# A change to a kernel

A Trainium2 kernel in raw Bass. Each change is traced through the code before it is run; then its result is given, and at the end why.

## The inputs

From the reference program:

~~~python
kernel_name = 'mk_flamingo_gated_d1_seqx_r4_3ddd8d'
~~~

The reference program's inputs, by name, type and shape:

~~~text
x: float32 [4, 512, 512]
ctx_2048: float32 [4, 1601, 512]
g_xattn: float32 [1]
g_ffn: float32 [1]
L0_ffn_w_gate: float32 [1408, 512]
L0_ffn_w_up: float32 [1408, 512]
L0_ffn_w_down: float32 [512, 1408]
L0_ffn_up_reorder_index: int32 [512]
L0_ffn_down_reorder_index: int32 [1408]
~~~

## The kernel

This version passes the check below. Parts that the changes do not touch are left out, as marked.

~~~python
import concourse.bass as bass
from concourse import mybir
from contextlib import ExitStack
def flamingo_gated_block(nc, x_d, ctx_d, gx_d, gf_d, wg_d, wu_d, wd_d, didx_d, out_d):
    nc.disable_value_cache = True
    f32, f16, bf16, i32 = mybir.dt.float32, mybir.dt.float16, mybir.dt.bfloat16, mybir.dt.int32
    ALU = mybir.AluOpType
    ACT = mybir.ActivationFunctionType
    AX = mybir.AxisListType
    B, S, D = x_d.shape
    SK = ctx_d.shape[1]
    I = wg_d.shape[0]
    P = 128
    H = 16
    HD = D // H
    SCALE = HD ** -0.5
    MASKED = -10000.0
    QT = S // P
    NG, GH = 4, 4
    GALL = B * NG
    NEAR = SK - S
    NT = (SK + P - 1) // P
    KT = [(P * t, min(P, SK - P * t)) for t in range(NT)]
    Q0 = [max(0, P * t - NEAR) for t in range(NT)]
    DT = NEAR // P
    BAND = P - NEAR % P
    VW = HD + 1
    ST = 3 * HD + 1
    IT = I // P
    DC = D // P
    GC = 4
    CW = I // GC
    FP8_MAX = 448.0
    EXP_BITS = 0x7F800000
    MIN_EXP, ROUND = 2.0 ** -6, 1.5 * 2.0 ** 20
    NEG = -1.0e30
    EPS = 1e-5
    NP = 6
    LAG = 2
    NR = 4
    NJ = 2 * IT + DC
    PAIRS = GH // 2
    STEPS = PAIRS * NT
    SPB = NG * STEPS
    K_CUT = 8 * P
    assert IT * P == I and DT + QT == NT - 1
    chunks = []
    for hp in range(PAIRS):
        for qt in range(QT):
            end = NEAR + P * (qt + 1)
            for c in range((end + 511) // 512):
                chunks.append((hp, qt, c, 512 * c, min(512 * c + 512, end)))
    CH = len(chunks)
    assert CH == STEPS
    AHEAD = 6
    def max_job_at(at):
        gg, j = divmod(at + AHEAD, STEPS)
        return (gg + 1, j) if gg + 1 < GALL else None
    STAGE_AT, SUMS_AT, SUF_AT, FINISH_AT, MT_AT = {5: 1, 7: 2, 13: 0}, 7, 11, STEPS - AHEAD, 23
    PARTS = (1, 2, 0)
    LAST = GALL * STEPS
    TILES = B * QT
    TILE_STEPS = 27
    def tile_base(n):
        return STEPS * (n + NG) + 9 if n < TILES - QT else LAST + 7 + 13 * (n - TILES + QT)
    END = tile_base(TILES - 1) + TILE_STEPS
    def tiles_at(at):
        return [(n, at - tile_base(n)) for n in range(TILES) if 0 <= at - tile_base(n) < TILE_STEPS]
    def before_in_set(n):
        return n - 1 if n < TILES - QT else n - 2
    ROWS_AT, UP_AT, HIDDEN_AT, DOWN_AT = 5, (7, 9, 11, 13), 23, 25
    def weight_base(j):
        return 1 + 7 * j if j < DC else 1 + 7 * DC + 3 * (j - DC)
    def weight_turn_at(j):
        return weight_base(j) + (6 if j < DC else 4)
    def turned_at(at):
        pp, rest = divmod(at - 4, NT)
        return pp - 1 if rest == 0 and 1 <= pp <= GALL * PAIRS else None
    number, order, dve_count, act_count = {}, [], {}, {}
    def numbered(*job):
        number[job] = len(number)
        order.append(job)
        if job[0] not in ("weight", "shift", "rows", "hidden"):
            dve_count[job] = len(dve_count) + 1
        if job[0] in ("weight", "shift", "rows", "hidden") or job[0] == "up" and job[1] < TILES - QT:
            act_count[job] = len(act_count) + 1
    for part in PARTS:
# ... lines 88 to 91 left out
    for part in PARTS:
        numbered("stage", 1, part)
    for j in range(AHEAD):
        numbered("max", 1, j)
    for at in range(END):
        gg, u = divmod(at, STEPS)
        if gg + 2 < GALL and u in STAGE_AT:
            numbered("stage", gg + 2, STAGE_AT[u])
        if turned_at(at) is not None:
            numbered("turn", turned_at(at))
        if gg < GALL and u == SUF_AT:
            numbered("suf", gg)
        if max_job_at(at) is not None:
            numbered("max", *max_job_at(at))
        if gg + 1 < GALL and u == MT_AT:
            numbered("shift", gg + 1)
        for n, k in tiles_at(at):
            if k == ROWS_AT:
                numbered("rows", n)
            if k in UP_AT:
                numbered("up", n, UP_AT.index(k))
            if k == HIDDEN_AT:
                numbered("hidden", n)
# ... lines 115 to 119 left out
    with ExitStack() as ctx:
        def sb(name, shape, dt=f32):
            return ctx.enter_context(nc.sbuf_tensor(name, shape, dt))
        def sem(name):
            return ctx.enter_context(nc.semaphore(name))
# ... lines 125 to 141 left out
        xs = sb("xs", [P, 3, QT, D])
# ... lines 143 to 154 left out
        stat = sb("stat", [P, QT, 6])
        mv, mvf = sb("mv", [P, QT, 2]), sb("mvf", [P, QT, 2])
        ve = sb("ve", [P, QT])
        rstd, rstdf = sb("rstd", [P, QT]), sb("rstdf", [P, QT])
# ... lines 159 to 180 left out
        def tile_set(n):
            return 1 if n >= TILES - QT and n % 2 == 0 else 0
        def rows_of(n):
            e = tile_set(n)
            return (t_v[e][:, 0:D], t_v[e][:, D:2 * D], t_m[e][:, 0:D], t_q[e][:, 0:D],
                    t_T[e][:, 0:D].rearrange("p (c n) -> p c n", c=DC))
        def weight_job(j):
            if j < DC:
                return (t_g[0], t_u[0])[j % 2], (t_m[0], t_v[0])[j % 2], (t_q[0], t_T[0])[j % 2]
            i, half_of = (j - DC) % NR // 2, slice((j - DC) % 2 * D, (j - DC) % 2 * D + D)
            return (t_g[0], t_u[0])[i][:, half_of], (t_m[0], t_v[0])[i][:, half_of], (t_q[0], t_T[0])[j % 2][:, 0:D]
        ps = ctx.enter_context(nc.psum_tensor("ps", [P, 8, 512], f32))
        def bank16(n, dt):
            return ps[:, n, :].bitcast(dt)
        def bank(job):
            return 4 + 2 * (number[job] % 2)
        def slot(job):
            return ps[:, bank(job):bank(job) + 2, :].rearrange("p a b -> p (a b)")
# ... lines 199 to 204 left out
        x_in, ksrc_in, vf_in = [sem(f"x_in{t}") for t in range(QT)], sem("ksrc_in"), [sem(f"vf_in{t}") for t in range(NT)]
        var_ready, rstd_ready, varf_ready, rstdf_ready = sem("var_ready"), sem("rstd_ready"), sem("varf_ready"), sem("rstdf_ready")
        dve_free, act_free = sem("dve_free"), sem("act_free")
        xl_ready, st_mm, hi_done = sem("xl_ready"), sem("st_mm"), sem("hi_done")
# ... lines 209 to 222 left out
        STK = 6 * 16
        def unit(gg, u, j):
            return 2 * (gg * STEPS + u) + j
        def load_x(sp, b):
            for qt in range(QT):
                if b >= 3:
                    sp.wait_ge(out_st[qt], 16 * (b - 2))
                sp.dma_start(xs[:, b % 3, qt, :], x_d[b, qt * P:(qt + 1) * P, :]).then_inc(x_in[qt], 16)
        def load_keys(sp, gg):
            b, g = divmod(gg, NG)
            if gg >= 1:
                sp.wait_ge(st_mm, 3 * gg - 1)
            cols = slice(g * P, (g + 1) * P)
            n = (NT - 1) * P
            sp.dma_start(ksrc[:, 0:NT - 1, :], ctx_d[b, 0:n, cols].rearrange("(t p) d -> p t d", p=P)).then_inc(ksrc_in, 16)
            sp.dma_start(ksrc[0:SK - n, NT - 1, :], ctx_d[b, n:SK, cols]).then_inc(ksrc_in, 16)
        def load_values(sp, b, t):
            k0, kn = KT[t]
            if b >= 1:
                last = unit(b * NG - 1, STEPS - NT + t, 1)
                sp.wait_ge(pv_done, last + 1)
            elif t == NT - 1:
                sp.wait_ge(tail_zero, 1)
            sp.dma_start(vf[0:kn, t, :, 0:HD], ctx_d[b, k0:k0 + kn, :].rearrange("p (h d) -> p h d", h=H)).then_inc(vf_in[t], 16)
        def load_down(sp, o):
            if o >= 2:
                sp.wait_ge(wq_ready, o - 1)
            sp.dma_start(weight_job(o)[0], wd_d[o * P:(o + 1) * P, :]).then_inc(wdn_in[o], 16)
        def put_heads(sp, gg, i):
            s = gg % 2
            if gg >= 2:
                sp.wait_ge(qk_mm, unit(gg - 2, i * NT + NT - 1, 1) + 1)
            for r in (2 * i, 2 * i + 1):
                rows = slice(HD * r, HD * r + HD)
                for part in range(3):
                    sp.dma_start(kst[s][HD * part:HD * part + HD, r, :], (kTh, kTl, kTh)[part][rows, s, :]).then_inc(stk[s][r], 16)
                    sp.dma_start(qst[s][HD * part:HD * part + HD, r, :], (qTh, qTh, qTl)[part][rows, s, :]).then_inc(stk[s][r], 16)
        def put_shift(sp, gg):
            sp.wait_ge(act_free, act_count["shift", gg])
            sp.dma_start(qst[gg % 2][ST - 1:ST, :, :], mrow[:, :]).then_inc(mrow_in[gg % 2], 16)
        def put_out(sp, n):
            b, qt = divmod(n, QT)
            sp.wait_ge(y_done, n + 1)
            sp.dma_start(out_d[b, qt * P:(qt + 1) * P, :], xs[:, b % 3, qt, :]).then_inc(out_st[qt], 16)
        @block.sync
        def _(sp):
# ... lines 269 to 274 left out
            for t in range(3):
                load_values(sp, 0, t)
            sp.wait_ge(dve_free, dve_count["stage", 0, 0])
            for i in range(PAIRS):
                put_heads(sp, 0, i)
            for t in range(3, NT):
                load_values(sp, 0, t)
            put_shift(sp, 0)
            for o in range(2):
                load_down(sp, o)
            load_keys(sp, 2)
            sp.wait_ge(dve_free, dve_count["stage", 1, 0])
            for i in range(PAIRS):
                put_heads(sp, 1, i)
            for gg in range(GALL):
                b, g = divmod(gg, NG)
                if gg == 0:
                    load_down(sp, 2)
                    load_down(sp, 3)
                if g == 1 and b + 1 < B:
                    load_x(sp, b + 1)
                if gg + 3 < GALL:
                    load_keys(sp, gg + 3)
                if gg >= NG + 1:
                    put_out(sp, gg - NG - 1)
                if gg + 2 < GALL:
                    sp.wait_ge(dve_free, dve_count["stage", gg + 2, 0])
                    put_heads(sp, gg + 2, 0)
                if g == NG - 1 and b + 1 < B:
                    for t in range(8):
                        load_values(sp, b + 1, t)
                if gg + 1 < GALL:
                    put_shift(sp, gg + 1)
                if g == NG - 1 and b + 1 < B:
                    load_values(sp, b + 1, 8)
                    load_values(sp, b + 1, 9)
                if gg + 2 < GALL:
                    put_heads(sp, gg + 2, 1)
                if g == NG - 1 and b + 1 < B:
                    for t in range(10, NT):
                        load_values(sp, b + 1, t)
            for n in range(GALL - NG - 1, TILES):
                put_out(sp, n)
            for qt in range(QT):
                sp.wait_ge(out_st[qt], 16 * B)
        def gather_rows(pool, j):
            i = (j - DC) % NR
            pool.wait_ge(wq_ready, j - NR + 1 if j >= DC + NR else DC - 1 + (j >= DC + 2))
            nc.gpsimd.indirect_dma_start(
                out=weight_job(j)[0], out_offset=None, in_=(wg_d if j % 2 == 0 else wu_d)[:, :],
                in_offset=bass.IndirectOffsetOnAxis(ap=idx[:, (j - DC) // 2:(j - DC) // 2 + 1], axis=0)).then_inc(wrow_in[i], 16)
        def weight_quant(pool, j):
            rows, m, q = weight_job(j)
            pool.wait_ge(w_added, j + 1)
            if j >= 2:
                pool.wait_ge(wT_mm, j - 1)
            nc.gpsimd.tensor_tensor(q, rows, m, ALU.subtract).then_inc(wq_ready, 1)
        def round_rows(pool, n):
            _, v, m, q, _ = rows_of(n)
            pool.wait_ge(qx_added, n + 1)
            if n >= 1:
                pool.wait_ge(qtT_mm, before_in_set(n) + 1)
            nc.gpsimd.tensor_tensor(q, v, m, ALU.subtract).then_inc(qx_ready, 1)
        def gate_up(pool, n, c):
            e, cols = tile_set(n), slice(c * CW, (c + 1) * CW)
            if n < TILES - QT:
                pool.wait_ge(act_free, act_count["up", n, c])
                nc.gpsimd.tensor_tensor(t_u[e][:, cols], t_u[e][:, cols], wsb[:, I + c * CW:I + (c + 1) * CW],
                                        ALU.mult).then_inc(gated, 1)
                pool.wait_ge(gated, GC * n + c + 1)
            pool.wait_ge(dve_free, dve_count["up", n, c])
            nc.gpsimd.tensor_tensor(t_u[e][:, cols], t_u[e][:, cols], t_g[e][:, cols], ALU.mult).then_inc(gu_ready, 1)
        def round_hidden(pool, n):
            e = tile_set(n)
            pool.wait_ge(qt_added, n + 1)
            pool.wait_ge(qxT_mm, n + 1)
            nc.gpsimd.tensor_tensor(t_q[e], t_v[e], t_m[e], ALU.subtract).then_inc(qt_ready, 1)
        def add_hidden(pool, n):
            b, qt = divmod(n, QT)
            pool.wait_ge(dve_free, dve_count["down", n])
            nc.gpsimd.tensor_tensor(xs[:, b % 3, qt, :], xs[:, b % 3, qt, :], t_g[tile_set(n)][:, 0:D], ALU.add).then_inc(y_done, 1)
        def add_update(pool, pp):
            b, h = pp // (NG * PAIRS), 2 * (pp % (NG * PAIRS))
            cols = slice(h * HD, (h + 2) * HD)
            pool.wait_ge(upd_ready, pp + 1)
            nc.gpsimd.tensor_tensor(xs[:, b % 3, :, cols], xs[:, b % 3, :, cols],
                                    upd[:, :, :, :].rearrange("p t h d -> p t (h d)"), ALU.add).then_inc(xs_done, 1)
        def row_std(pool, b):
            pool.wait_ge(var_ready, b + 1)
            nc.gpsimd.tensor_tensor(rstd[:, :], ve[:, :], half[:, :], ALU.pow).then_inc(rstd_ready, 1)
        def out_row_std(pool, b):
            pool.wait_ge(varf_ready, b + 1)
            nc.gpsimd.tensor_tensor(rstdf[:, :], ve[:, :], half[:, :], ALU.pow).then_inc(rstdf_ready, 1)
        def value_sums(pool, gg):
            b, g = divmod(gg, NG)
            heads = slice(GH * g, GH * g + GH)
            if g == 0:
                for t in range(NT - 3, NT):
                    pool.wait_ge(vf_in[t], 16 * (b + 1))
            if gg >= 1:
                pool.wait_ge(suf_mm, gg)
            nc.gpsimd.tensor_copy(vsum[:, 2, :, :], vf[:, NT - 1, heads, 0:HD]).then_inc(vsum_ready, 1)
            nc.gpsimd.tensor_tensor(vsum[:, 1, :, :], vf[:, NT - 2, heads, 0:HD], vf[:, NT - 1, heads, 0:HD], ALU.add).then_inc(vsum_ready, 1)
            pool.wait_ge(vsum_ready, 3 * gg + 2)
            nc.gpsimd.tensor_tensor(vsum[:, 0, :, :], vf[:, NT - 3, heads, 0:HD], vsum[:, 1, :, :], ALU.add).then_inc(vsum_ready, 1)
        def masked_count(pool, gg):
            pool.wait_ge(w_done, gg + 1)
            nc.gpsimd.tensor_tensor(cw[:, gg % 2, :, :], w[:, gg % 2, :, :], count[:, :].unsqueeze(2).broadcast_to([P, QT, GH]),
                                    ALU.mult).then_inc(cw_ready, 1)
        @block.gpsimd
        def _(pool):
# ... lines 386 to 406 left out
            nc.gpsimd.tensor_copy(idb[:, :], idf[:, :]).then_inc(consts, 1)
            nc.gpsimd.memset(vf[:, :, :, HD:VW], 1.0).then_inc(vones_in, 1)
            pool.wait_ge(consts, 15)
            pool.wait_ge(vones_in, 1)
            nc.gpsimd.memset(vf[64:P, NT - 1, :, 0:HD], 0.0).then_inc(tail_zero, 1)
            pool.wait_ge(tail_zero, 1)
            nc.gpsimd.memset(kst[0][ST - 1:ST, :, :], 1.0).then_inc(ones_in[0], 1)
            pool.wait_ge(ones_in[0], 1)
            row_std(pool, 0)
            masked_count(pool, 0)
            pool.wait_ge(idx_in, 16)
            for at in range(END):
                gg, u = divmod(at, STEPS)
                if turned_at(at) is not None:
                    add_update(pool, turned_at(at))
                if at >= NG * STEPS and gg % NG == 0 and u == 6:
                    out_row_std(pool, gg // NG - 1)
                if gg < GALL - NG and gg % NG == 1 and u == 18:
                    row_std(pool, gg // NG + 1)
                if gg + 1 < GALL and u == MT_AT:
                    masked_count(pool, gg + 1)
                if gg < GALL and u == SUMS_AT:
                    value_sums(pool, gg)
                for n, k in tiles_at(at):
                    if k == 4:
                        round_rows(pool, n)
                    if k - 1 in UP_AT:
                        gate_up(pool, n, UP_AT.index(k - 1))
                    if k == 21:
                        round_hidden(pool, n)
                    if k == DOWN_AT:
                        add_hidden(pool, n)
                for j in range(NJ):
# ... lines 440 to 447 left out
        def weight_scale(act, j):
            rows = weight_job(j)[0]
            act.wait_ge(wscale_ready, j + 1)
            nc.scalar.activation(rows, rows, ACT.Copy, scale=wsc[:, j % 2, 2:3]).then_inc(wrow_used, 1)
            if j >= 1:
                act.wait_ge(wT_mm, j)
            nc.scalar.activation(diag[:, :], idf[:, :], ACT.Copy, scale=wsc[:, j % 2, 1:2]).then_inc(diag_ready, 1)
        def weight_keep(act, j):
# ... lines 456 to 458 left out
            if j >= DC:
# ... lines 460 to 462 left out
                nc.scalar.copy(wsb[:, c0 + t * P:c0 + (t + 1) * P], scales).then_inc(act_free, 1)
            else:
                nc.scalar.copy(wdn[:, 0:8, j * P:(j + 1) * P], bank16(n, bf16).rearrange("p (c n) -> p c n", c=8))
                nc.scalar.copy(wdn[:, 8:IT, j * P:(j + 1) * P],
                               bank16(n + 1, bf16)[:, 0:(IT - 8) * P].rearrange("p (c n) -> p c n", n=P))
                nc.scalar.copy(wdb[:, j * P:(j + 1) * P], scales).then_inc(act_free, 1)
        def stage_cols(part):
            return ((0, S), (0, K_CUT), (K_CUT, SK))[part]
        def stage_high(act, gg, part):
            c0, c1 = stage_cols(part)
            act.wait_ge(st_mm, 3 * gg + PARTS.index(part) + 1)
            if gg >= 2 and part == PARTS[0]:
                for r in range(GH):
                    act.wait_ge(stk[gg % 2][r], (gg // 2) * STK)
            to = (qTh, kTh, kTh)[part]
            nc.scalar.copy(to[:, gg % 2, c0:c1], slot(("stage", gg, part))[:, 0:c1 - c0]).then_inc(hi_done, 1)
        def norm_cols(act, gg):
            b, g = divmod(gg, NG)
            act.wait_ge(nmr_ready, b + 1)
            if gg >= 1:
                act.wait_ge(st_mm, 3 * gg)
            for qt in range(QT):
                nc.scalar.activation(xlg[:, qt, :], xs[:, b % 3, qt, g * P:(g + 1) * P], ACT.Identity, bias=nmr[:, qt:qt + 1],
                                     scale=rstd[:, qt:qt + 1]).then_inc(xl_ready, 1)
        def shift_copy(act, gg):
            act.wait_ge(mT_mm, gg + 1)
            if gg >= 1:
                act.wait_ge(mrow_in[(gg - 1) % 2], ((gg - 1) // 2 + 1) * 16)
            nc.scalar.copy(mrow[:, :], slot(("shift", gg)).bitcast(f16)[0:GH, 0:S]).then_inc(act_free, 1)
        def masked_weight(act, gg):
            act.wait_ge(m_ready, gg + 1)
            if gg >= 2:
                act.wait_ge(dve_free, dve_count["suf", gg - 2])
                act.wait_ge(cw_ready, gg - 1)
            nc.scalar.activation(w[:, gg % 2, :, :], m16[:, gg % 2, :, :], ACT.Exp, bias=cneg[:, 0:1],
                                 scale=SCALE).then_inc(w_done, 1)
        def out_copy(act, pp):
            act.wait_ge(pv_done, 2 * (pp + 1) * NT)
            if pp >= 1:
                act.wait_ge(o_tr, pp)
            nc.scalar.copy(oT[0:64 + VW, :], ps[0:64 + VW, 2 + pp % 2, :]).then_inc(o_ev, 1)
        def exps(act, gg, u):
            t = u % NT
            kn, q0 = KT[t][1], Q0[t]
            for j in range(2):
                n = unit(gg, u, j)
                act.wait_ge(qk_mm, n + 1)
                if n >= NP:
                    act.wait_ge(pv_done, n - NP + 1)
                nc.scalar.activation(pr[0:kn, n % NP, q0:S], ps[0:kn, j, q0:S], ACT.Exp, scale=SCALE).then_inc(ex_done, 1)
        def norm_rows(act, n):
            b, qt = divmod(n, QT)
            act.wait_ge(nmrf_ready, b + 1)
            if n >= 1:
                act.wait_ge(qt_ready, before_in_set(n) + 1)
            if n == 0:
                act.wait_ge(wq_ready, NJ)
            nc.scalar.activation(rows_of(n)[0], xs[:, b % 3, qt, :], ACT.Identity, bias=nmrf[:, qt:qt + 1],
                                 scale=rstdf[:, qt:qt + 1]).then_inc(rows_normed, 1)
        def scale_rows(act, n):
            xc, v = rows_of(n)[0:2]
            act.wait_ge(rscale_ready, n + 1)
            nc.scalar.activation(v, xc, ACT.Copy, scale=scs[:, n % QT, 2:3]).then_inc(rows_scaled, 1)
        def turn_rows(act, n):
            act.wait_ge(qxT_mm, n + 1)
            if n >= 1:
                act.wait_ge(dn_mm, before_in_set(n) + 1)
            nc.scalar.copy(rows_of(n)[4], bank16(bank(("rows", n)), bf16)[:, 0:D].rearrange("p (c n) -> p c n", c=DC)).then_inc(act_free, 1)
        def take_up(act, n, c):
            act.wait_ge(gu_mm, GC * n + c + 1)
            if n >= 1 and c == 0:
                act.wait_ge(v_ready, GC * (before_in_set(n) + 1))
            nc.scalar.activation(t_u[tile_set(n)][:, c * CW:(c + 1) * CW], ps[:, bank(("up", n, c)) + 1, 0:CW], ACT.Copy,
                                 scale=scs[:, n % QT, 3:4]).then_inc(act_free, 1)
        def bend_gate(act, n, c):
            e, cols = tile_set(n), slice(c * CW, (c + 1) * CW)
            act.wait_ge(dve_free, dve_count["up", n, c])
            nc.scalar.activation(t_v[e][:, cols], t_g[e][:, cols], ACT.Tanh, scale=0.5).then_inc(th_done, 1)
        def scale_hidden(act, n):
            v = t_v[tile_set(n)]
            act.wait_ge(hscale_ready, n + 1)
            nc.scalar.activation(v, v, ACT.Copy, scale=scs[:, n % QT, 6:7]).then_inc(hidden_scaled, 1)
        def turn_hidden(act, n):
            to = t_T[tile_set(n)].rearrange("p (c n) -> p c n", c=IT)
            k = bank(("hidden", n))
            act.wait_ge(qtT_mm, n + 1)
            nc.scalar.copy(to[:, 0:8, :], bank16(k, bf16).rearrange("p (c n) -> p c n", c=8))
            nc.scalar.copy(to[:, 8:IT, :],
                           bank16(k + 1, bf16)[:, 0:(IT - 8) * P].rearrange("p (c n) -> p c n", n=P)).then_inc(act_free, 1)
        @block.scalar
        def _(act):
            act.wait_ge(consts, 15)
            act.wait_ge(gate_mm, 1)
            nc.scalar.activation(tg[:, :], ps[:, 0, 0:2], ACT.Tanh).then_inc(gate_th, 1)
            stage_high(act, 0, 1)
            norm_cols(act, 0)
            stage_high(act, 0, 2)
            stage_high(act, 0, 0)
            norm_cols(act, 1)
            shift_copy(act, 0)
            masked_weight(act, 0)
            for part in PARTS:
                stage_high(act, 1, part)
            norm_cols(act, 2)
            for at in range(END):
                gg, u = divmod(at, STEPS)
                if gg + 2 < GALL and u in STAGE_AT:
                    stage_high(act, gg + 2, STAGE_AT[u])
                if gg < GALL:
                    exps(act, gg, u)
                if turned_at(at + 2) is not None:
                    out_copy(act, turned_at(at + 2))
                if gg + 1 < GALL and u == MT_AT:
                    shift_copy(act, gg + 1)
                    masked_weight(act, gg + 1)
                if u == MT_AT + 2 and gg + 3 < GALL:
                    norm_cols(act, gg + 3)
                for n, k in tiles_at(at):
                    if k == 0:
                        norm_rows(act, n)
                    if k == 2:
                        scale_rows(act, n)
                    if k == ROWS_AT:
                        turn_rows(act, n)
                    if k in UP_AT and n < TILES - QT:
                        take_up(act, n, UP_AT.index(k))
                    if k - 1 in UP_AT:
                        bend_gate(act, n, UP_AT.index(k - 1))
                    if k == 17:
                        scale_hidden(act, n)
                    if k == HIDDEN_AT:
                        turn_hidden(act, n)
# ... lines 595 to 599 left out
        def free_slot(pe, job):
            if number[job] < 2:
                return
            before = order[number[job] - 2]
            if before in dve_count:
                pe.wait_ge(dve_free, dve_count[before])
            if before in act_count:
                pe.wait_ge(act_free, act_count[before])
        def stage_turn(pe, gg, part):
            job = ("stage", gg, part)
            free_slot(pe, job)
            to = slot(job)
            if part == 0:
                pe.wait_ge(xl_ready, QT * (gg + 1))
                for qt in range(QT):
                    last = nc.tensor.transpose(to[:, qt * P:(qt + 1) * P], xlg[:, qt, :], idf[:, :])
            else:
                if part == 1:
                    pe.wait_ge(ksrc_in, 32 * (gg + 1))
                c0, c1 = stage_cols(part)
                for t in range(NT):
                    k0, kn = KT[t]
                    if c0 <= k0 < c1:
                        last = nc.tensor.transpose(to[:, k0 - c0:k0 - c0 + kn], ksrc[0:kn, t, :], idf[0:kn, 0:kn])
            last.then_inc(st_mm, 1)
        def max_turn(pe, gg, j):
            job = ("max", gg, j)
            hp, qt, c, k0, k1 = chunks[j]
            free_slot(pe, job)
            if j == 0:
                pe.wait_ge(hi_done, 3 * gg + 3)
            d0 = NEAR + P * qt
            lo, hi = max(k0, d0), min(k1, d0 + P)
            for i in range(2):
                rows = slice(HD * (2 * hp + i), HD * (2 * hp + i + 1))
                last = nc.tensor.matmul(slot(job)[:, 512 * i:512 * i + k1 - k0], qTh[rows, gg % 2, qt * P:(qt + 1) * P],
                                        kTh[rows, gg % 2, k0:k1], start=True, stop=(hi <= lo))
            if hi > lo:
                for i in range(2):
                    last = nc.tensor.matmul(slot(job)[:, 512 * i + lo - k0:512 * i + hi - k0], maskT[:, :],
                                            idb[:, lo - d0:hi - d0], start=False, stop=True)
            last.then_inc(mx_mm, 1)
        def shift_turn(pe, gg):
            job = ("shift", gg)
            free_slot(pe, job)
            pe.wait_ge(m_ready, gg + 1)
            for qt in range(QT):
                last = nc.tensor.transpose(slot(job).bitcast(f16)[0:GH, qt * P:(qt + 1) * P], m16[:, gg % 2, qt, :], idh[:, :])
            last.then_inc(mT_mm, 1)
        def suffix_turn(pe, gg):
            job = ("suf", gg)
# ... lines 651 to 659 left out
            last = nc.tensor.matmul(slot(job)[:, 0:S], later[:, 1, :], vf[:, DT + 1:DT + 1 + QT, heads, 0:HD], start=False, stop=True)
            last.then_inc(suf_mm, 1)
        def out_turn(pe, pp):
            job = ("turn", pp)
            free_slot(pe, job)
            pe.wait_ge(o_ev, pp + 1)
            n = 64 + VW
            for qt in range(QT):
                last = nc.tensor.transpose(slot(job)[:, qt * n:(qt + 1) * n], oT[0:n, qt * P:(qt + 1) * P], idf[0:n, 0:n])
            last.then_inc(o_tr, 1)
        def scores(pe, gg, u):
            i, t = divmod(u, NT)
# ... lines 672 to 678 left out
            for j in range(2):
# ... lines 680 to 687 left out
                if t >= DT:
                    m0 = NEAR % P if t == DT else 0
                    n_m = min(P - m0, S - q0)
                    for a, e in halves:
                        last = nc.tensor.matmul(ps[a:e, j, q0:q0 + n_m], idb[:, a:e], maskT[:, m0:m0 + n_m], start=False, stop=True)
                last.then_inc(qk_mm, 1)
        def values(pe, gg, u):
            i, t = divmod(u, NT)
# ... lines 696 to 710 left out
        def rows_turn(pe, n):
            job, q = ("rows", n), rows_of(n)[3]
            free_slot(pe, job)
            pe.wait_ge(qx_ready, n + 1)
            for c in range(DC):
                last = nc.tensor.transpose(bank16(bank(job), bf16)[:, c * P:(c + 1) * P], q[:, c * P:(c + 1) * P], idb[:, :])
            last.then_inc(qxT_mm, 1)
        def up_turn(pe, n, c):
            job, qxT = ("up", n, c), rows_of(n)[4]
# ... lines 720 to 724 left out
            for side in range(2):
                for k in range(DC):
                    last = nc.tensor.matmul(ps[:, bank(job) + side, 0:CW], qxT[:, k, :],
                                            wgu[:, k, side * I + c * CW:side * I + (c + 1) * CW],
                                            start=(k == 0), stop=(k == DC - 1))
            last.then_inc(gu_mm, 1)
        def hidden_turn(pe, n):
            job, q = ("hidden", n), t_q[tile_set(n)]
            free_slot(pe, job)
            pe.wait_ge(qt_ready, n + 1)
            for c in range(IT):
                last = nc.tensor.transpose(bank16(bank(job) + c // 8, bf16)[:, (c % 8) * P:(c % 8 + 1) * P],
                                           q[:, c * P:(c + 1) * P], idb[:, :])
            last.then_inc(qtT_mm, 1)
        def down_turn(pe, n):
            job, qtT = ("down", n), t_T[tile_set(n)].rearrange("p (c n) -> p c n", c=IT)
            free_slot(pe, job)
            pe.wait_ge(act_free, act_count["hidden", n])
            for c in range(IT):
                last = nc.tensor.matmul(ps[:, bank(job), :], qtT[:, c, :], wdn[:, c, :], start=(c == 0), stop=(c == IT - 1))
            last.then_inc(dn_mm, 1)
        def weight_turn(pe, j):
            job, q = ("weight", j), weight_job(j)[2]
            free_slot(pe, job)
            pe.wait_ge(wq_ready, j + 1)
            n = bank(job)
            quant = (q.rearrange("p (c n) -> p c n", c=DC) if j >= DC else q.rearrange("p (n c) -> p c n", c=IT))
            for c in range(DC if j >= DC else IT):
                nc.tensor.transpose(bank16(n + c // 8, bf16)[:, (c % 8) * P:(c % 8 + 1) * P], quant[:, c, :], idb[:, :])
            pe.wait_ge(diag_ready, j + 1)
            nc.tensor.matmul(ps[:, n + 1, 512 - P:512], onesf[:, :], diag[:, :], start=True, stop=True).then_inc(wT_mm, 1)
        @block.tensor
        def _(pe):
# ... lines 758 to 770 left out
            for at in range(END):
# ... lines 772 to 780 left out
                if gg + 1 < GALL and u == MT_AT:
                    shift_turn(pe, gg + 1)
                if gg < GALL:
                    scores(pe, gg, u)
                if LAG <= at < LAST + LAG:
                    values(pe, (at - LAG) // STEPS, (at - LAG) % STEPS)
                for n, k in tiles_at(at):
                    if k == ROWS_AT:
                        rows_turn(pe, n)
                    if k in UP_AT:
                        up_turn(pe, n, UP_AT.index(k))
                    if k == HIDDEN_AT:
                        hidden_turn(pe, n)
# ... lines 794 to 798 left out
        class Steps:
            def __init__(self, dve):
                self.dve, self.n = dve, 0
            def step(self, ins):
                ins.then_inc(dve_s, 1)
                self.n += 1
                return ins
            def settle(self):
                self.dve.wait_ge(dve_s, self.n)
        def take_exponent(s, v, m):
            s.step(nc.vector.tensor_scalar(m.bitcast(i32), v.bitcast(i32), EXP_BITS, None, ALU.bitwise_and))
        def make_rounder(s, m):
            s.settle()
            s.step(nc.vector.tensor_scalar(m, m, MIN_EXP, ROUND, ALU.max, ALU.mult))
        def add_rounder(s, v, m):
            s.settle()
            return nc.vector.tensor_tensor(v, v, m, ALU.add)
        def weight_stats(dve, s, j):
            rows = weight_job(j)[0]
            if j < DC:
                dve.wait_ge(wdn_in[j], 16)
            else:
                dve.wait_ge(wrow_in[(j - DC) % NR], 16 * ((j - DC) // NR + 1))
            if j >= 2:
                dve.wait_ge(diag_ready, j - 1)
            s.step(nc.vector.tensor_reduce(wsc[:, j % 2, 0:1], rows, AX.X, ALU.max, apply_absolute_value=True))
            s.settle()
            s.step(nc.vector.tensor_scalar(wsc[:, j % 2, 1:2], wsc[:, j % 2, 0:1], 1.0 / FP8_MAX, None, ALU.mult))
            s.settle()
            nc.vector.reciprocal(wsc[:, j % 2, 2:3], wsc[:, j % 2, 1:2]).then_inc(wscale_ready, 1)
        def weight_exponent(dve, s, j):
            rows, m, _ = weight_job(j)
            dve.wait_ge(wrow_used, j + 1)
            if j >= 2:
                dve.wait_ge(wq_ready, j - 1)
            take_exponent(s, rows, m)
        def weight_add(dve, s, j):
            rows, m, _ = weight_job(j)
            add_rounder(s, rows, m).then_inc(w_added, 1)
        def row_stats(dve, s, b, to):
            for qt in range(QT):
                s.step(nc.vector.bn_stats(stat[:, qt, :], xs[:, b % 3, qt, :]))
            s.settle()
            dve.nop(nofuse=True)
            for qt in range(QT):
                s.step(nc.vector.bn_aggr(to[:, qt, :], stat[:, qt, :]))
            s.settle()
            return nc.vector.tensor_scalar(ve[:, :], to[:, :, 1], EPS, None, ALU.add)
        def norm_stats(dve, s, b):
            for qt in range(QT):
                dve.wait_ge(x_in[qt], 16 * (b + 1))
            if b >= 2:
                dve.wait_ge(rstdf_ready, b - 1)
            row_stats(dve, s, b, mv).then_inc(var_ready, 1)
        def out_stats(dve, s, b):
            dve.wait_ge(xs_done, (b + 1) * NG * PAIRS)
            row_stats(dve, s, b, mvf).then_inc(varf_ready, 1)
        def norm_shift(dve, b):
            dve.wait_ge(rstd_ready, b + 1)
            if b >= 1:
                dve.wait_ge(xl_ready, QT * NG * b)
            nc.vector.scalar_tensor_tensor(nmr[:, :], mv[:, :, 0], -1.0, rstd[:, :], ALU.mult, ALU.mult).then_inc(nmr_ready, 1)
        def out_shift(dve, b):
            dve.wait_ge(rstdf_ready, b + 1)
            if b >= 1:
                dve.wait_ge(rows_normed, QT * b)
            nc.vector.scalar_tensor_tensor(nmrf[:, :], mvf[:, :, 0], -1.0, rstdf[:, :], ALU.mult, ALU.mult).then_inc(nmrf_ready, 1)
        def stage_low(dve, gg, part):
            c0, c1 = stage_cols(part)
            dve.wait_ge(hi_done, 3 * gg + PARTS.index(part) + 1)
            hi, lo = ((qTh, qTl), (kTh, kTl), (kTh, kTl))[part]
            nc.vector.tensor_tensor(lo[:, gg % 2, c0:c1], slot(("stage", gg, part))[:, 0:c1 - c0], hi[:, gg % 2, c0:c1],
                                    ALU.subtract).then_inc(dve_free, 1)
        def max_reduce(dve, gg, j):
            hp, qt, c, k0, k1 = chunks[j]
            dve.wait_ge(mx_mm, gg * CH + j + 1)
            if gg >= 1 and j == 0:
                dve.wait_ge(m_ready, gg)
            both = slot(("max", gg, j)).rearrange("p (a b) -> p a b", a=2)
            nc.vector.tensor_reduce(mch[:, qt, 2 * hp:2 * hp + 2, c], both[:, :, 0:k1 - k0], AX.X, ALU.max).then_inc(dve_free, 1)
        def max_finish(dve, s, gg):
            dve.wait_ge(dve_free, dve_count["max", gg, CH - 1])
            if gg >= 2:
                dve.wait_ge(mT_mm, gg - 1)
                dve.wait_ge(w_done, gg - 1)
            s.step(nc.vector.tensor_reduce(mg[:, :, :], mch[:, :, :, :], AX.X, ALU.max))
            s.settle()
            s.step(nc.vector.tensor_tensor(mg[:, :, :], mg[:, :, :], floor[:, :, :], ALU.max))
            s.settle()
            nc.vector.tensor_scalar(m16[:, gg % 2, :, :], mg[:, :, :], -1.0, None, ALU.mult).then_inc(m_ready, 1)
        def suffix_weigh(dve, gg):
            dve.wait_ge(suf_mm, gg + 1)
            dve.wait_ge(w_done, gg + 1)
            nc.vector.tensor_tensor(sw[:, :, :].rearrange("p t (h d) -> p (t h) d", h=GH),
                                    slot(("suf", gg))[:, 0:S].rearrange("p (n d) -> p n d", d=HD),
                                    w[:, gg % 2, :, :].rearrange("p t h -> p (t h)").unsqueeze(2).broadcast_to([P, QT * GH, HD]),
                                    ALU.mult).then_inc(dve_free, 1)
        def join_out(dve, s, pp):
# ... lines 897 to 903 left out
            for j in range(2):
                s.step(nc.vector.tensor_tensor(den[:, 0, :, j], cw[:, k, :, 2 * i + j], sums[j], ALU.add))
            for j in range(2):
                h = 2 * i + j
                ins = nc.vector.tensor_tensor(cmb[:, :, j, :], got[:, :, 64 * j:64 * j + HD], sw[:, :, h * HD:(h + 1) * HD], ALU.add)
                if j == 0:
                    s.step(ins)
            s.settle()
            ins.then_inc(dve_free, 1)
# ... lines 913 to 922 left out
        def rows_stats(dve, s, n):
            b, qt = divmod(n, QT)
            sc, xc = scs[:, qt, :], rows_of(n)[0]
            dve.wait_ge(rows_normed, n + 1)
            s.step(nc.vector.tensor_reduce(sc[:, 0:1], xc, AX.X, ALU.max, apply_absolute_value=True))
            s.settle()
            s.step(nc.vector.tensor_scalar(sc[:, 1:2], sc[:, 0:1], 1.0 / FP8_MAX, None, ALU.mult))
            s.settle()
            s.step(nc.vector.tensor_scalar(sc[:, 3:4], sc[:, 1:2], 0.5, None, ALU.mult))
            nc.vector.reciprocal(sc[:, 2:3], sc[:, 1:2]).then_inc(rscale_ready, 1)
        def rows_round(dve, s, n):
            _, v, m, _, _ = rows_of(n)
            dve.wait_ge(rows_scaled, n + 1)
            take_exponent(s, v, m)
            make_rounder(s, m)
            add_rounder(s, v, m).then_inc(qx_added, 1)
        def gate_scaled(dve, s, n, c):
            e, cols = tile_set(n), slice(c * CW, (c + 1) * CW)
            dve.wait_ge(gu_mm, GC * n + c + 1)
            if n >= 1 and c == 0:
                dve.wait_ge(y_done, before_in_set(n) + 1)
            if n >= TILES - QT:
                if c == 0:
                    dve.wait_ge(v_ready, GC * (before_in_set(n) + 1))
                s.step(nc.vector.scalar_tensor_tensor(t_u[e][:, cols], ps[:, bank(("up", n, c)) + 1, 0:CW], scs[:, n % QT, 3:4],
                                                      wsb[:, I + c * CW:I + (c + 1) * CW], ALU.mult, ALU.mult))
                s.settle()
            nc.vector.scalar_tensor_tensor(t_g[e][:, cols], ps[:, bank(("up", n, c)), 0:CW], scs[:, n % QT, 1:2],
                                           wsb[:, cols], ALU.mult, ALU.mult).then_inc(dve_free, 1)
        def hidden_chunk(dve, s, n, c):
            e, cols = tile_set(n), slice(c * CW, (c + 1) * CW)
            dve.wait_ge(th_done, GC * n + c + 1)
            dve.wait_ge(gu_ready, GC * n + c + 1)
            nc.vector.scalar_tensor_tensor(t_v[e][:, cols], t_v[e][:, cols], 1.0, t_u[e][:, cols], ALU.add, ALU.mult).then_inc(v_ready, 1)
            dve.wait_ge(v_ready, GC * n + c + 1)
            s.step(nc.vector.tensor_reduce(hmax[:, c:c + 1], t_v[e][:, cols], AX.X, ALU.max, apply_absolute_value=True))
        def hidden_stats(dve, s, n):
            sc = scs[:, n % QT, :]
            s.settle()
            s.step(nc.vector.tensor_reduce(sc[:, 4:5], hmax[:, :], AX.X, ALU.max))
            s.settle()
            s.step(nc.vector.tensor_scalar(sc[:, 5:6], sc[:, 4:5], 1.0 / FP8_MAX, None, ALU.mult))
            s.settle()
            s.step(nc.vector.tensor_scalar(sc[:, 7:8], sc[:, 5:6], tg[:, 1:2], None, ALU.mult))
            nc.vector.reciprocal(sc[:, 6:7], sc[:, 5:6]).then_inc(hscale_ready, 1)
        def hidden_exponent(dve, s, n):
            e = tile_set(n)
            dve.wait_ge(hidden_scaled, n + 1)
            take_exponent(s, t_v[e], t_m[e])
        def out_scaled(dve, s, n):
            s.settle()
            dve.wait_ge(dn_mm, n + 1)
            nc.vector.scalar_tensor_tensor(t_g[tile_set(n)][:, 0:D], ps[:, bank(("down", n)), :], scs[:, n % QT, 7:8], wdb[:, :],
                                           ALU.mult, ALU.mult).then_inc(dve_free, 1)
        @block.vector
        def _(dve):
            nc.vector.memset(ps[:, 2:4, :], 0.0).then_inc(ps_clear, 1)
            nc.vector.memset(kst[1][ST - 1:ST, :, :], 1.0).then_inc(ones_in[1], 1)
            dve.wait_ge(consts, 15)
            s = Steps(dve)
            norm_stats(dve, s, 0)
            norm_shift(dve, 0)
            for part in PARTS:
                stage_low(dve, 0, part)
            for j in range(CH):
                max_reduce(dve, 0, j)
            max_finish(dve, s, 0)
            for part in PARTS:
                stage_low(dve, 1, part)
            for j in range(AHEAD):
                max_reduce(dve, 1, j)
            dve.wait_ge(gate_th, 1)
            for at in range(END):
                gg, u = divmod(at, STEPS)
                if gg + 1 < GALL and u == FINISH_AT:
                    max_finish(dve, s, gg + 1)
                if gg + 2 < GALL and u in STAGE_AT:
                    stage_low(dve, gg + 2, STAGE_AT[u])
                if turned_at(at) is not None:
                    join_out(dve, s, turned_at(at))
                if gg < GALL and u == SUF_AT:
                    suffix_weigh(dve, gg)
                if max_job_at(at) is not None:
                    max_reduce(dve, *max_job_at(at))
                if at >= NG * STEPS and gg % NG == 0 and u == 6:
                    out_stats(dve, s, gg // NG - 1)
                if at >= NG * STEPS and gg % NG == 0 and u == 7:
                    out_shift(dve, gg // NG - 1)
                if gg < GALL - NG and gg % NG == 1 and u == 18:
                    norm_stats(dve, s, gg // NG + 1)
                if gg < GALL - NG and gg % NG == 1 and u == 19:
                    norm_shift(dve, gg // NG + 1)
                for n, k in tiles_at(at):
                    if k == 1:
                        rows_stats(dve, s, n)
                    if k == 3:
                        rows_round(dve, s, n)
                    if k in UP_AT:
                        gate_scaled(dve, s, n, UP_AT.index(k))
                    if k - 3 in UP_AT:
                        hidden_chunk(dve, s, n, UP_AT.index(k - 3))
                    if k == 16:
                        hidden_stats(dve, s, n)
                    if k == 18:
                        hidden_exponent(dve, s, n)
# ... lines 1028 to 1033 left out
                for j in range(NJ):
# ... lines 1035 to 1037 left out
                    if at == base + 2:
                        weight_exponent(dve, s, j)
                    if at == base + (3 if j < DC else 2):
                        make_rounder(s, weight_job(j)[1])
                    if at == base + (4 if j < DC else 2):
                        weight_add(dve, s, j)
_INS = ['x', 'ctx_2048', 'g_xattn', 'g_ffn', 'L0_ffn_w_gate', 'L0_ffn_w_up', 'L0_ffn_w_down', 'L0_ffn_down_reorder_index']
def kernel(**inputs):
# ... lines 1046 to 1051 left out
    for name in _INS:
        a = np.ascontiguousarray(inputs[name])
        arrays[f"in_{name}"] = a
        args.append(nc.dram_tensor(f"in_{name}", a.shape, mb.dt.from_np(a.dtype), kind="ExternalInput").ap())
    out = nc.dram_tensor("out_0", inputs['x'].shape, mb.dt.float32, kind="ExternalOutput").ap()
    flamingo_gated_block(nc, *args, out)
    r = run(nc, [arrays], core_ids=[0])
    return r.results[0]["out_0"]
~~~

## The check

Each version is built for the chip and then run in the instruction-level simulator with its race detector on. The run must end, and the outputs must be finite and agree with the reference within bounds. A version can fail by a data race, a semaphore race, a deadlock, NaN or inf, wrong values, a read of memory that it has not written, or a refusal by the build. The simulator fills memory that was never written with NaN and refuses most reads of bytes that still belong to an earlier tile.

## Change 1, to the kernel above

~~~diff
--- before.py
+++ after.py
@@ -46,23 +46,27 @@
     assert IT * P == I and DT + QT == NT - 1
     chunks = []
     for hp in range(PAIRS):
+        full, last = [], []
         for qt in range(QT):
             end = NEAR + P * (qt + 1)
             for c in range((end + 511) // 512):
-                chunks.append((hp, qt, c, 512 * c, min(512 * c + 512, end)))
+                k0, k1 = 512 * c, min(512 * c + 512, end)
+                (full if k1 - k0 == 512 else last).append((hp, qt, c, k0, k1))
+        chunks += full[0:4] + [last[2], last[0], last[1], last[3]] + full[4:]
     CH = len(chunks)
     assert CH == STEPS
     AHEAD = 6
     def max_job_at(at):
         gg, j = divmod(at + AHEAD, STEPS)
         return (gg + 1, j) if gg + 1 < GALL else None
-    STAGE_AT, SUMS_AT, SUF_AT, FINISH_AT, MT_AT = {5: 1, 7: 2, 13: 0}, 7, 11, STEPS - AHEAD, 23
+    STAGE_AT, SUMS_AT, SUF_AT, FINISH_AT, MT_AT = {10: 1, 13: 2, 19: 0}, 7, 11, STEPS - AHEAD, 23
+    NORM_AT, X_STATS_AT, OUT_STATS_AT = (7, 8, 9, 16), (12, 13, 14, 15), (6, 7, 8, 9)
     PARTS = (1, 2, 0)
     LAST = GALL * STEPS
     TILES = B * QT
     TILE_STEPS = 27
     def tile_base(n):
-        return STEPS * (n + NG) + 9 if n < TILES - QT else LAST + 7 + 13 * (n - TILES + QT)
+        return STEPS * (n + NG) + 15 if n < TILES - QT else LAST + 7 + 13 * (n - TILES + QT)
     END = tile_base(TILES - 1) + TILE_STEPS
     def tiles_at(at):
         return [(n, at - tile_base(n)) for n in range(TILES) if 0 <= at - tile_base(n) < TILE_STEPS]
@@ -297,11 +301,14 @@
                     load_keys(sp, gg + 3)
                 if gg >= NG + 1:
                     put_out(sp, gg - NG - 1)
+                if g == NG - 1 and b + 1 < B:
+                    for t in range(4):
+                        load_values(sp, b + 1, t)
                 if gg + 2 < GALL:
                     sp.wait_ge(dve_free, dve_count["stage", gg + 2, 0])
                     put_heads(sp, gg + 2, 0)
                 if g == NG - 1 and b + 1 < B:
-                    for t in range(8):
+                    for t in range(4, 8):
                         load_values(sp, b + 1, t)
                 if gg + 1 < GALL:
                     put_shift(sp, gg + 1)
@@ -419,8 +426,10 @@
                 gg, u = divmod(at, STEPS)
                 if turned_at(at) is not None:
                     add_update(pool, turned_at(at))
-                if at >= NG * STEPS and gg % NG == 0 and u == 6:
+                if NG <= gg < GALL and gg % NG == 0 and u == 11:
                     out_row_std(pool, gg // NG - 1)
+                if at == LAST + 6:
+                    out_row_std(pool, B - 1)
                 if gg < GALL - NG and gg % NG == 1 and u == 18:
                     row_std(pool, gg // NG + 1)
                 if gg + 1 < GALL and u == MT_AT:
@@ -476,12 +485,12 @@
                     act.wait_ge(stk[gg % 2][r], (gg // 2) * STK)
             to = (qTh, kTh, kTh)[part]
             nc.scalar.copy(to[:, gg % 2, c0:c1], slot(("stage", gg, part))[:, 0:c1 - c0]).then_inc(hi_done, 1)
-        def norm_cols(act, gg):
+        def norm_cols(act, gg, tiles):
             b, g = divmod(gg, NG)
             act.wait_ge(nmr_ready, b + 1)
             if gg >= 1:
                 act.wait_ge(st_mm, 3 * gg)
-            for qt in range(QT):
+            for qt in tiles:
                 nc.scalar.activation(xlg[:, qt, :], xs[:, b % 3, qt, g * P:(g + 1) * P], ACT.Identity, bias=nmr[:, qt:qt + 1],
                                      scale=rstd[:, qt:qt + 1]).then_inc(xl_ready, 1)
         def shift_copy(act, gg):
@@ -555,15 +564,14 @@
             act.wait_ge(gate_mm, 1)
             nc.scalar.activation(tg[:, :], ps[:, 0, 0:2], ACT.Tanh).then_inc(gate_th, 1)
             stage_high(act, 0, 1)
-            norm_cols(act, 0)
+            norm_cols(act, 0, range(QT))
             stage_high(act, 0, 2)
             stage_high(act, 0, 0)
-            norm_cols(act, 1)
+            norm_cols(act, 1, range(QT))
             shift_copy(act, 0)
             masked_weight(act, 0)
             for part in PARTS:
                 stage_high(act, 1, part)
-            norm_cols(act, 2)
             for at in range(END):
                 gg, u = divmod(at, STEPS)
                 if gg + 2 < GALL and u in STAGE_AT:
@@ -575,8 +583,8 @@
                 if gg + 1 < GALL and u == MT_AT:
                     shift_copy(act, gg + 1)
                     masked_weight(act, gg + 1)
-                if u == MT_AT + 2 and gg + 3 < GALL:
-                    norm_cols(act, gg + 3)
+                if gg + 2 < GALL and u in NORM_AT:
+                    norm_cols(act, gg + 2, [NORM_AT.index(u)])
                 for n, k in tiles_at(at):
                     if k == 0:
                         norm_rows(act, n)
@@ -835,24 +843,27 @@
         def weight_add(dve, s, j):
             rows, m, _ = weight_job(j)
             add_rounder(s, rows, m).then_inc(w_added, 1)
-        def row_stats(dve, s, b, to):
-            for qt in range(QT):
-                s.step(nc.vector.bn_stats(stat[:, qt, :], xs[:, b % 3, qt, :]))
+        def row_stats(s, b, qt):
+            s.step(nc.vector.bn_stats(stat[:, qt, :], xs[:, b % 3, qt, :]))
+        def row_variance(dve, s, to):
             s.settle()
             dve.nop(nofuse=True)
             for qt in range(QT):
                 s.step(nc.vector.bn_aggr(to[:, qt, :], stat[:, qt, :]))
             s.settle()
             return nc.vector.tensor_scalar(ve[:, :], to[:, :, 1], EPS, None, ALU.add)
-        def norm_stats(dve, s, b):
-            for qt in range(QT):
-                dve.wait_ge(x_in[qt], 16 * (b + 1))
+        def norm_stats(dve, s, b, qt):
+            dve.wait_ge(x_in[qt], 16 * (b + 1))
+            row_stats(s, b, qt)
+        def norm_variance(dve, s, b):
             if b >= 2:
                 dve.wait_ge(rstdf_ready, b - 1)
-            row_stats(dve, s, b, mv).then_inc(var_ready, 1)
-        def out_stats(dve, s, b):
+            row_variance(dve, s, mv).then_inc(var_ready, 1)
+        def out_stats(dve, s, b, qt):
             dve.wait_ge(xs_done, (b + 1) * NG * PAIRS)
-            row_stats(dve, s, b, mvf).then_inc(varf_ready, 1)
+            row_stats(s, b, qt)
+        def out_variance(dve, s, b):
+            row_variance(dve, s, mvf).then_inc(varf_ready, 1)
         def norm_shift(dve, b):
             dve.wait_ge(rstd_ready, b + 1)
             if b >= 1:
@@ -980,7 +991,9 @@
             nc.vector.memset(kst[1][ST - 1:ST, :, :], 1.0).then_inc(ones_in[1], 1)
             dve.wait_ge(consts, 15)
             s = Steps(dve)
-            norm_stats(dve, s, 0)
+            for qt in range(QT):
+                norm_stats(dve, s, 0, qt)
+            norm_variance(dve, s, 0)
             norm_shift(dve, 0)
             for part in PARTS:
                 stage_low(dve, 0, part)
@@ -1004,12 +1017,23 @@
                     suffix_weigh(dve, gg)
                 if max_job_at(at) is not None:
                     max_reduce(dve, *max_job_at(at))
-                if at >= NG * STEPS and gg % NG == 0 and u == 6:
-                    out_stats(dve, s, gg // NG - 1)
-                if at >= NG * STEPS and gg % NG == 0 and u == 7:
-                    out_shift(dve, gg // NG - 1)
-                if gg < GALL - NG and gg % NG == 1 and u == 18:
-                    norm_stats(dve, s, gg // NG + 1)
+                if NG <= gg < GALL and gg % NG == 0:
+                    if u in OUT_STATS_AT:
+                        out_stats(dve, s, gg // NG - 1, OUT_STATS_AT.index(u))
+                    if u == 10:
+                        out_variance(dve, s, gg // NG - 1)
+                    if u == 12:
+                        out_shift(dve, gg // NG - 1)
+                if at == LAST + 6:
+                    for qt in range(QT):
+                        out_stats(dve, s, B - 1, qt)
+                    out_variance(dve, s, B - 1)
+                if at == LAST + 7:
+                    out_shift(dve, B - 1)
+                if gg < GALL - NG and gg % NG == 1 and u in X_STATS_AT:
+                    norm_stats(dve, s, gg // NG + 1, X_STATS_AT.index(u))
+                if gg < GALL - NG and gg % NG == 1 and u == 17:
+                    norm_variance(dve, s, gg // NG + 1)
                 if gg < GALL - NG and gg % NG == 1 and u == 19:
                     norm_shift(dve, gg // NG + 1)
                 for n, k in tiles_at(at):
~~~

### Trace

1. The diff, hunk by hunk.
 - `chunks`: full 512-wide chunks and the remainders are reordered per head pair. This touches max jobs, `mch` and slots.
 - `STAGE_AT` becomes {10: 1, 13: 2, 19: 0}. `NORM_AT`, `X_STATS_AT` and `OUT_STATS_AT` are new, and `tile_base` moves from +9 to +15.
 - SP: `load_values` t 0..3 moves ahead of `put_heads(sp, gg + 2, 0)`.
 - Pool: `out_row_std` moves to u 11, with the last batch at `LAST + 6` (`rstdf`).
 - ACT: `norm_cols` takes a tile list. The pre-loop call for group 2 and the u 25 call for `gg + 3` go; `gg + 2` at u 7, 8, 9, 16 comes in (`xlg`, `nmr`, `rstd`, `xl_ready`).
 - DVE: statistics are split per tile, with separate variance steps (`stat`, `mv`, `mvf`, `ve`, `var_ready`, `varf_ready`).

2. Shapes. The `vf[64:P, NT - 1]` memset, the 1024-column stage slots and `DT + QT == NT - 1` fit QT = 4, SK = 1601, NT = 13, NEAR = 1089, DT = 8. Then STEPS = 26, AHEAD = 6 and FINISH_AT = 20.

3. Does `chunks` keep its count and coverage? Ends are 1217, 1345, 1473, 1601, so qt 0..2 have two full chunks each and qt 3 three, and each qt has one remainder. That is 9 full and 4 in `last`; 4 + 4 + 5 = 13 per pair, CH = 26. Each (qt, c) lands once in `mch`. The mask test recomputes lo and hi per chunk: qt 3, c 2 gives 1473..1536, inside the full chunk. `max_finish` waits on job CH-1, which is still last in number. Coverage and count hold.

4. Does the later stage still precede its max jobs? Group gg+2 stages at u 10, 13, 19. Max job 0 of gg+2 is at u = 20, since divmod(20+6, 26) = (1, 0), and PE waits `hi_done` 3*gg+3. `numbered` and DVE use the same order (stage, turn, suf, max), so the `dve_free` counts agree. The PE lines 772 to 780 are not printed.

5. Can SP's earlier `load_values` block itself? At g = 3 the wait is on `pv_done` for step 13+t of the same gg; t = 3 is step 16, executed at u = 18. Preceding waits are `load_keys` (stage part 2, u 13) and `put_out` (y_done of n = gg-5, now 15+25 = 40, so u 14). Nothing PE does by u 18 needs `put_heads(gg + 2)` or batch b+1 values. Tiles 0..3 of `vf` are read by the value matmuls alone; the suffix and `vsum` reads start at tile DT = 8. No cycle appears.

6. Output norm. `out_stats` runs at u 6..9, variance at 10, Pool at 11, `out_shift` at 12, and the tile's `norm_rows` at u 15 waits `nmrf_ready`. Does `out_row_std` overwrite `rstdf` too early? The previous batch's last `norm_rows` is at u 15 of the previous gg, and DVE's `rows_stats` waits `rows_normed` before reaching the new variance and `varf_ready`. That orders it. At the tail, `LAST + 6` and `LAST + 7` match the former u 6 and 7 at gg = GALL. Tile TILES-5 now ends at LAST+15, overlapping the tile at LAST+7, which is in set 1, with a different `scs` column.

7. Input norm: who still reads `rstd` and `nmr` when they are rewritten? For batch b the rewrite happens at gg = 4(b-1)+1. Readers are ACT's `norm_cols` for the old batch, whose last group is 4b-1 = gg+2 in that same gg. So at gg = 1, `norm_cols(act, 3, ...)` reads batch 0's `rstd` at u 7, 8, 9, 16, with `scale=rstd[:, qt:qt + 1]`.
 `nmr`: `norm_shift` at u 19 waits `xl_ready` ≥ QT*NG*b = 16, which counts tile 3 of group 3. That closes `nmr`.

8. `rstd`: Pool's `row_std` at u 18 is `pool.wait_ge(var_ready, b + 1)` and then the write of `rstd[:, :]`. It has no wait on `xl_ready`. `var_ready` comes from DVE's `norm_variance` at u 17. Does DVE know by then that ACT passed u 16?
 Its waits up to that point: `x_in` (SP only), `rstdf_ready` for b ≥ 2, those of `join_out` at u 17, whose `o_tr` goes back to ACT's `out_copy` at u 15, and `mx_mm` of the max job at u 17. `stage_low` for part 0, which would carry the chain `xl_ready` → `st_mm` → `hi_done`, is now at u 19, after the variance.

9. Through PE? Printed PE waits on `xl_ready` sit only in `stage_turn` part 0, at u 19. ACT's order at u 16 is `exps` first, then `norm_cols` tile 3. So even a PE that has seen all of exps(16) has not seen `norm_cols` finish; exps(17) would show it, and that is not needed for the max job at u 17. The wait lines of `scores` and `values` are left out, but values run with LAG 2 and scores of step 17 need no exps of step 17.

10. Through tiles or weights? At gg = 5, tile 1 has base 26*5+15, so u 15: `norm_rows` is at u 15 on ACT before the u 16 copy, DVE's `rows_stats` at u 16 waits only that, `scale_rows` is at u 17, and `rows_round` waits for it at u 18, after the variance. Pool has no tile op at u 16..18.
 At gg = 1 (at 42..44), DVE's `weight_exponent(8)` at 43 is later in the loop body than the variance. Pool's weight schedule is in left-out lines; weight work near these steps could order that one instance. Weight bases end at 92, so gg = 5 (batch 2, at 130..155) has none.

11. How did the old schedule order it? Group 3's `norm_cols` was at gg 0, u 25, and part 0 of stage 3 at gg 1, u 13 made DVE wait on `hi_done` before `norm_stats` at u 18. Both ends moved: part 0 is now at u 19 and the copy at u 16. ACT and Pool are independent engines synchronised only by semaphores, as the Trainium skill's architecture page states, so where no weight work orders them, tile 3's read of `rstd` and Pool's write are unordered.

12. Other `norm_cols` points. Group 2, formerly pre-loop, is done at gg 0, u 7..16, before its stage part 0 at u 19. The `xlg` rewrite still waits `st_mm` 3*gg. The tile at u 9 is carried to DVE by later scores and max jobs; only the tile at u 16 lacks a link.

13. Weighing: chunk order, SP moves, output norm and `nmr` hold. The `rstd` write at u 18 against ACT's tile 3 read from u 16 has no connecting wait at gg = 5 (batch 2), and recurs for the later batch. If Pool ran ahead, values would also be wrong, but an ordering detector meets the race first. The forecast is a data race on `rstd`.

Verdict before the run: it fails with a data race (chance of passing: 12 in 100).

### Result

The version failed with a data race.

~~~text
RaceCondition: Single-core race (core 0)
WRITE(rstd) without proper synchronization with prior op READ(rstd) which is Activation instruction #496, but this WRITE is only synchronized with Activation instructions through #493.
Prior Instruction I-2833 : ACT Activation wait:S[st_mm]>=21 out=[dt.float32@xlg_set+384:[[512, 128], [1, 128]]] in=[dt.float32@xs_set+3968:[[6144, 128], [1, 128]], dt.float32@nmr_set+3:[[4, 128], [1, 1]], dt.float32@rstd_set+3:[[4, 128], [1, 1]], 0] func=ActivationFunctionType.Identity  update:S[xl_ready]++1
Current Instruction I-1016 :  PL TensorTensor wait:S[var_ready]>=3 out=[dt.float32@rstd_set:[[4, 128], [1, 4]]] in=[dt.float32@ve_set:[[4, 128], [1, 4]], dt.float32@half_set:[[4, 128], [1, 4]]] op=AluOpType.pow  update:S[rstd_ready]++1
~~~

## Trying a fix

Step 8 found it: `var_ready>=3` is `row_std(pool, 2)`; #496, with `st_mm>=21`, is group 7's tile 3 copy, past the known #493. A repair must count that read before Pool writes `rstd`; waiting in `row_std` keeps the new schedule. `norm_shift` already has that wait.

~~~diff
--- before.py
+++ after.py
@@ -369,4 +369,6 @@
         def row_std(pool, b):
             pool.wait_ge(var_ready, b + 1)
+            if b >= 1:
+                pool.wait_ge(xl_ready, QT * NG * b)
             nc.gpsimd.tensor_tensor(rstd[:, :], ve[:, :], half[:, :], ALU.pow).then_inc(rstd_ready, 1)
         def out_row_std(pool, b):
~~~

After group 4b-1 the count is 16b, so the wait covers every read of the old `rstd`. Further increments need `nmr_ready` b + 1, which follows this write, so none can come early. ACT's copy at u 16 needs nothing Pool issues from u 18 on, so no cycle appears. `rstdf`, `ve` and `nmr` are already ordered. The remaining risk is a fault behind left-out lines, such as the order of slots. Chance of passing: 86 in 100.

The patched version passed the check.

The run confirms that the `xl_ready` wait in `row_std` orders the `rstd` write after the old reads, and no other fault showed in the simulator's check; it was not run on a chip. The patch cures the race. It gives up only Pool's freedom to write, and to go on with its later instructions, before those copies end; the new schedule stays. No other printed place needs the wait: `norm_shift` has its own.

## Why change 1 failed

The rule is that of the Trainium skill's architecture overview: engines run independently and only semaphores order them, so an overwrite by another engine needs a chain of waits from the last read. Before the change, part 0's `hi_done` wait on DVE, ahead of the statistics, supplied that chain to the same Pool line.

On a chip a late ACT could read the next batch's `rstd`, so harm is possible; not run.

The trace in hindsight. Steps 7 and 8 decided it and their conclusion holds for b = 2, and step 11 correctly names the lost protection. The numbers hold on a recount: 4·4·2 = 32 for `xl_ready` at b = 2, and weight job 8 has base 41, so its exponent is at 43.

Step 10 left the first instance, b = 1, open because Pool's weight schedule is left out. The message names b = 2, where step 10 found no weight work. The patched version waits there too, for 16.

Step 9 leaned on the left-out `scores` and `values`; the failing run settles that they do not order the pair.

To carry over. When reads of a shared buffer and its overwrite by another engine are rescheduled, trace each read's completion to the rewrite through actual waits, here `rstd` as well as `nmr`. A wait moved behind the signal that releases the overwrite no longer orders the two through that signal.
